# A change to a kernel

A Trainium2 kernel in raw Bass. Each change is traced through the code before it is run; then its result is given, and at the end why.

## The inputs

The reference program's inputs, by name, type and shape:

~~~text
x: float32 [8, 512, 256]
ctx_512: float32 [8, 1601, 128]
g_xattn: float32 [1]
g_ffn: float32 [1]
L0_xattn_Wk: float32 [256, 256]
L0_xattn_bk: float32 [256]
L0_xattn_Wq: float32 [256, 256]
L0_xattn_bq: float32 [256]
L0_xattn_Wv: float32 [256, 256]
L0_xattn_bv: float32 [256]
L0_xattn_Wck: float32 [128, 256]
L0_xattn_bck: float32 [256]
L0_xattn_Wcq: float32 [256, 256]
L0_xattn_bcq: float32 [256]
L0_xattn_Wcv: float32 [128, 256]
L0_xattn_bcv: float32 [256]
L0_xattn_Wp: float32 [256, 256]
L0_xattn_bp: float32 [256]
L0_ffn_router_W: float32 [2, 256, 6]
L0_ffn_router_b: float32 [2, 6]
L0_ffn_gate_bias: float32 [2, 6]
L0_ffn_exp_Wup: float32 [6, 256, 256]
L0_ffn_exp_bup: float32 [6, 256]
L0_ffn_exp_Wg: float32 [6, 256, 256]
L0_ffn_exp_bg: float32 [6, 256]
L0_ffn_exp_Wdown: float32 [6, 256, 256]
L0_ffn_exp_bdown: float32 [6, 256]
L0_ffn_share_Wup: float32 [256, 512]
L0_ffn_share_bup: float32 [512]
L0_ffn_share_Wg: float32 [256, 256]
L0_ffn_share_bg: float32 [256]
L0_ffn_share_Wdown: float32 [256, 256]
L0_ffn_share_bdown: float32 [256]
L0_ffn_norm_w: float32 [2, 256]
~~~

## The kernel

This version passes the check below. Parts that the changes do not touch are left out, as marked.

~~~python
from contextlib import ExitStack
import numpy as np
import concourse.bass as bass
import concourse.mybir as mybir
from concourse.alu_op_type import AluOpType as ALU
ACT = mybir.ActivationFunctionType
AX = mybir.AxisListType
F32, F32R, BF16 = mybir.dt.float32, mybir.dt.float32r, mybir.dt.bfloat16
P = 128
B, T, C = 8, 512, 256
H, D = 16, 16
TC, CC = 1601, 128
KC = C // P
QT = T // P
G = 4
NG = H // G
NI = B * NG
GC = G * D
NK = T + TC
CTXT = -(-TC // P)
NKT = QT + CTXT
LASTK = TC - (CTXT - 1) * P
TCE = TC + TC % 2
SCALE = 1.0 / float(np.sqrt(D))
NEG = -3.0e38
NE, NS, NL, IW = 6, 2, 2, 256
NX = NE + NS
LN_EPS, RMS_EPS = 1e-5, 1e-6
QPART = [0, 0, 1]
KPART = [0, 1, 0]
KROWS = D * len(QPART)
NKE = NK + NK % 2
def bcast(ap, n, axis):
    shape = list(ap.shape)
    shape[axis] = n
    return ap.to_broadcast(shape)
class Res:
    def __init__(self, nc, ctx, prefix):
        self.nc, self.ctx, self.prefix, self.spare, self.sems = nc, ctx, prefix, {}, []
    def sb(self, name, shape, dt=F32):
        return self.ctx.enter_context(self.nc.sbuf_tensor(self.prefix + name, shape, dt))
    def ps(self, name, shape, dt=F32):
        return self.ctx.enter_context(self.nc.psum_tensor(self.prefix + name, shape, dt))
    def sem(self, name):
        s = self.ctx.enter_context(self.nc.semaphore(self.prefix + name))
        self.sems.append(s)
        return s
    def prime(self, credit=()):
        extra = dict(credit)
        with self.nc.Block() as block:
            def share(k):
                def body(eng):
                    for s in self.sems[k::4]:
                        eng.sem_inc(s, 1 + extra.get(s.name, 0))
                return body
            for k, engine in enumerate((block.gpsimd, block.vector, block.scalar, block.sync)):
                engine(share(k))
    def carrier(self, eng):
        if id(eng) not in self.spare:
            self.spare[id(eng)] = self.sem(f"spare{len(self.spare)}")
        eng.sem_inc(self.spare[id(eng)], 1)
def mm3(pe, out, wH, wL, xH, xL, start, stop):
    pe.matmul(out, wL, xH, start=start, stop=False)
    pe.matmul(out, wH, xL, start=False, stop=False)
    return pe.matmul(out, wH, xH, start=False, stop=stop)
WRITES = ("q0", "q1", "k0", "k1", "c0", "c1", "v")
def written(tag, batches):
    return (64 if tag == "v" else 32) * batches + 1
class First:
    def __init__(self, r_):
        self.K, self.Q = r_.sb("K0", [P, 2, NKE], F32R), r_.sb("Q0", [P, 2, 2, T], F32R)
        self.vraw = r_.sb("vraw0", [P, NKT, GC])
        self.zero = r_.sb("zero", [64 - KROWS, 2, 2, T])
# ... lines 74 to 99 stand in the diff
        wraw = r_.sb("wraw", [P, 4, KC, C])
        craw = r_.sb("craw", [P, 2, C])
        wH, wL = r_.sb("wH", [P, 4, KC, C], F32R), r_.sb("wL", [P, 4, KC, C], F32R)
        cH, cL = r_.sb("cH", [P, 2, C], F32R), r_.sb("cL", [P, 2, C], F32R)
        bcol = r_.sb("bcol", [P, 4, KC])
        bvrow = r_.sb("bvrow", [P, 2, C])
        xin, xn = r_.sb("xin", [P, QT, C]), r_.sb("xn", [P, QT, C])
        st6, st2 = r_.sb("st6", [P, QT, 6]), r_.sb("st2", [P, QT, 2])
        var, rstd, expo = r_.sb("var", [P, QT]), r_.sb("rstd", [P, QT]), r_.sb("expo", [P, QT])
        xH, xL = r_.sb("xH", [P, KC, T], F32R), r_.sb("xL", [P, KC, T], F32R)
        ctxr = r_.sb("ctxr", [P, TCE])
        ctxH, ctxL = r_.sb("ctxH", [P, TCE], F32R), r_.sb("ctxL", [P, TCE], F32R)
        qpart = r_.sb("qpart", [P, 2, KC, 2 * T], F32R)
        kpart = r_.sb("kpart", [P, 2, KC, NK], F32R)
        vbuf = r_.sb("vbuf", [P, NG, NKT, GC])
        NBANK = 6
        acc = [r_.ps(f"acc{i}", [P, T]) for i in range(NBANK)]
        tps = [r_.ps(f"tps{c}", [P, T]) for c in range(KC)]
        s_w, s_wH, s_wL = r_.sem("w"), r_.sem("wH"), r_.sem("wL")
        s_x, s_c = r_.sem("x"), r_.sem("c")
        s_cst, s_ln, s_var, s_rstd, s_xn = (r_.sem(n) for n in ("cst", "ln", "var", "rstd", "xn"))
        s_T, s_xH, s_xL = r_.sem("T"), r_.sem("xH"), r_.sem("xL")
        s_ctxH, s_ctxL = r_.sem("ctxH"), r_.sem("ctxL")
        s_out, s_h, s_fin = (r_.sem(n) for n in ("out", "h", "fin"))
        s_wr = first.s_wr
        r_.sems += s_wr.values()
        CH = [402, 400, 400, 400]
        outs = [("q", 0, 0, "q0"), ("q", 1, 0, "q0"), ("q", 0, 1, "q1"), ("q", 1, 1, "q1"),
                ("k", 2, 0, "k0"), ("k", 2, 1, "k1"), ("vs", 0), ("vs", 2)]
        NSELF = len(outs)
        for cg in range(KC):
            at = 0
            for n in CH:
                outs.append(("c", at, cg, f"c{cg}", n))
                at += n
        outs += [("vc", t) for t in range(0, CTXT, 2)]
        NO = len(outs)
        split = [k for k, o in enumerate(outs) if o[0] in "qkc"]
        rank = {k: j for j, k in enumerate(split)}
        NSP = len(split)
        def parts(o):
            if o[0] == "q":
                return qpart, o[2], o[1] * T, T, bcol[:, o[1], o[2]:o[2] + 1]
            if o[0] == "k":
                return kpart, o[2], 0, T, bcol[:, 2, o[2]:o[2] + 1]
            n = min(o[4], TC - o[1])
            return kpart, o[2], T + o[1], n, bcol[:, 3, o[2]:o[2] + 1]
        def writes(tag):
            return [k for k in split if outs[k][3] == tag]
        r_.prime({s_fin.name: NO})
        with nc.Block() as block:
            @block.sync
            def _(sp):
                sp.dma_start(xin[:, :, :], a["x"][0].rearrange("(t p) c -> p t c", p=P)).then_inc(s_x, 16)
                for n, w in enumerate(("Wq", "Wcq", "Wk", "Wv")):
                    sp.dma_start(wraw[:, n], a[w].rearrange("(k p) n -> p k n", p=P)).then_inc(s_w, 16)
                for n, w in enumerate(("Wck", "Wcv")):
                    sp.dma_start(craw[:, n], a[w]).then_inc(s_w, 16)
                sp.dma_start(bcol[:, :, :], a["bcol"]).then_inc(s_w, 16)
                for n, w in enumerate(("bv", "bcv")):
                    sp.dma_start(bvrow[:, n], a[w].rearrange("(o c) -> o c", o=1).to_broadcast([P, C])).then_inc(s_w, 16)
                sp.dma_start(ctxr[:, 0:TC], a["ctxT"][0]).then_inc(s_c, 16)
                def write(b, tag):
                    ks = writes(tag)
                    tile, cg, c0, _, _ = parts(outs[ks[0]])
                    n = sum(parts(outs[k])[3] for k in ks)
                    sp.wait_ge(s_fin, NO * (b + 1) + ks[-1] + 2)
                    for part in range(2):
                        dst = QS if tile is qpart else KS
                        row = dst[part].rearrange("(b r) c -> b r c", b=B)[bass.ds(b, 1), cg * P:(cg + 1) * P, c0:c0 + n]
                        sp.dma_start(row.rearrange("o r c -> (o r) c"), tile[:, part, cg, c0:c0 + n].bitcast(F32)).then_inc(s_wr[tag], 16)
                def load_x(n):
                    sp.wait_ge(s_xn, QT * n + 1)
                    sp.dma_start(xin[:, :, :], a["x"][bass.ds(n, 1)].rearrange("o (t p) c -> p (o t) c", p=P)).then_inc(s_x, 16)
                def body(b, more, more2):
                    if more:
                        sp.wait_ge(s_ctxL, b + 2)
                        sp.wait_ge(s_ctxH, b + 2)
                        sp.dma_start(ctxr[:, 0:TC], a["ctxT"][bass.ds(b + 1, 1)].rearrange("o c t -> (o c) t")).then_inc(s_c, 16)
                    for tag in ("q0", "q1", "k0", "k1", "c0", "c1"):
                        write(b, tag)
                        if tag == "q1" and more2:
                            load_x(b + 2)
                    sp.wait_ge(s_fin, NO * (b + 2) + 1)
                    for g in range(NG):
                        dst = VS.rearrange("(b g) p t c -> b g p t c", b=B)[bass.ds(b, 1), g]
                        sp.dma_start(dst.rearrange("o p t c -> (o p) t c"), vbuf[:, g]).then_inc(s_wr["v"], 16)
                load_x(1)
                with sp.Fori(0, B - 2) as b:
# ... lines 189 to 206 stand in the diff
                dve.wait_ge(s_wH, 7)
                for n in range(4):
                    dve.tensor_tensor(wL[:, n], wraw[:, n], wH[:, n].bitcast(F32), ALU.subtract).then_inc(s_wL, 1)
                for n in range(2):
                    dve.tensor_tensor(cL[:, n], craw[:, n], cH[:, n].bitcast(F32), ALU.subtract).then_inc(s_wL, 1)
                def statistics(n):
                    dve.wait_ge(s_x, 16 * (n + 1) + 1)
                    for t in range(QT):
                        dve.bn_stats(st6[:, t, :], xin[:, t, :]).then_inc(s_ln, 1)
                    dve.wait_ge(s_ln, 2 * QT * n + QT + 1)
                    r_.carrier(dve)
                    for t in range(QT):
                        dve.bn_aggr(st2[:, t, :], st6[:, t, :]).then_inc(s_ln, 1)
                    dve.wait_ge(s_ln, 2 * QT * (n + 1) + 1)
                    dve.tensor_scalar(var[:, :], st2[:, :, 1], LN_EPS, None, ALU.add).then_inc(s_var, 1)
                def normalise(n):
                    dve.wait_ge(s_rstd, n + 2)
                    dve.wait_ge(s_T, KC * n + 1)
                    for t in range(QT):
                        dve.tensor_scalar(xn[:, t, :], xin[:, t, :], st2[:, t, 0:1], rstd[:, t:t + 1],
                                          ALU.subtract, ALU.mult).then_inc(s_xn, 1)
                def x_low(n):
                    for c in range(KC):
                        dve.wait_ge(s_xH, KC * n + c + 2)
                        dve.tensor_tensor(xL[:, c, :], tps[c][:, :], xH[:, c, :].bitcast(F32), ALU.subtract).then_inc(s_xL, 1)
                def ctx_low(n):
                    dve.wait_ge(s_ctxH, n + 2)
                    dve.tensor_tensor(ctxL[:, :], ctxr[:, :], ctxH[:, :].bitcast(F32), ALU.subtract).then_inc(s_ctxL, 1)
                def body(b, more):
                    for k, o in enumerate(outs):
                        bank = acc[k % NBANK]
                        if k == 1 and more:
                            statistics(b + 1)
                        if k == 4 and more:
                            normalise(b + 1)
                        if k == NSELF + 1 and more:
                            x_low(b + 1)
                        if k in rank:
                            tile, cg, c0, n, bias = parts(o)
                            dve.wait_ge(s_h, b * NSP + rank[k] + 2)
                            dve.scalar_tensor_tensor(tile[:, 1, cg, c0:c0 + n], bank[:, 0:n], bias,
                                                     tile[:, 0, cg, c0:c0 + n].bitcast(F32), ALU.add, ALU.subtract
                                                     ).then_inc(s_fin, 1)
                            continue
                        dve.wait_ge(s_out, b * NO + k + 2)
                        if o == ("vs", 0):
                            dve.wait_ge(s_wr["v"], 64 * b + 1)
                        kind, t = o
                        row = 0 if kind == "vs" else 1
                        for i in range(2):
                            tt = t + i
                            if kind == "vc" and tt >= CTXT:
                                continue
                            rows = LASTK if kind == "vc" and tt == CTXT - 1 else P
                            slot = tt if kind == "vs" else QT + tt
                            ins = dve.tensor_tensor(vbuf[0:rows, :, slot, :],
                                                    bank[0:rows, i * C:(i + 1) * C].rearrange("p (g c) -> p g c", g=NG),
                                                    bvrow[0:rows, row, :].rearrange("p (g c) -> p g c", g=NG), ALU.add)
                        ins.then_inc(s_fin, 1)
                    if more:
                        ctx_low(b + 1)
                statistics(0)
                normalise(0)
                x_low(0)
                ctx_low(0)
                with dve.Fori(0, B - 1) as b:
                    body(b, True)
                body(B - 1, False)
            @block.scalar
            def _(act):
                act.wait_ge(s_w, 16 * 9 + 1)
                for n in range(4):
                    act.activation(wH[:, n], wraw[:, n], ACT.Copy).then_inc(s_wH, 1)
                for n in range(2):
                    act.activation(cH[:, n], craw[:, n], ACT.Copy).then_inc(s_wH, 1)
                def x_high(n):
                    act.wait_ge(s_out, (NO * n if isinstance(n, int) and n == 0 else NO * (n - 1) + NSELF) + 1)
                    for c in range(KC):
                        act.wait_ge(s_T, KC * n + c + 2)
                        act.activation(xH[:, c, :], tps[c][:, :], ACT.Copy).then_inc(s_xH, 1)
                def ctx_high(n):
                    act.wait_ge(s_c, 16 * (n + 1) + 1)
                    act.wait_ge(s_cst, 4)
                    act.wait_ge(s_out, NO * n + 1)
                    act.activation(ctxH[:, :], ctxr[:, :], ACT.Copy).then_inc(s_ctxH, 1)
                def body(b, more):
                    seen = set()
                    for k, o in enumerate(outs):
                        if k == NSELF and more:
                            x_high(b + 1)
                        if k not in rank:
                            continue
                        tile, cg, c0, n, bias = parts(o)
                        if o[3] not in seen:
                            act.wait_ge(s_wr[o[3]], 32 * b + 1)
                            seen.add(o[3])
                        act.wait_ge(s_out, b * NO + k + 2)
                        act.activation(tile[:, 0, cg, c0:c0 + n], acc[k % NBANK][:, 0:n], ACT.Identity,
                                       bias=bias, scale=1.0).then_inc(s_h, 1)
                    if more:
                        ctx_high(b + 1)
                x_high(0)
                ctx_high(0)
# ... lines 310 to 315 stand in the diff
                    pe.wait_ge(s_xn, QT * (n + 1) + 1)
                    pe.wait_ge(s_xL, KC * n + 1)
                    for c in range(KC):
                        for t in range(QT):
                            ins = pe.transpose(tps[c][:, t * P:(t + 1) * P], xn[:, t, c * P:(c + 1) * P], idf[:, :])
                        ins.then_inc(s_T, 1)
                def body(b, more):
                    for k, o in enumerate(outs):
                        if k == NSELF and more:
                            transpose_x(b + 1)
                        bank = acc[k % NBANK]
                        if k == 0:
                            pe.wait_ge(s_xL, KC * (b + 1) + 1)
                        if k == NSELF:
                            pe.wait_ge(s_ctxL, b + 2)
                        prev = k - NBANK if k >= NBANK else max(i for i in range(NO) if i % NBANK == k) - NO
                        pe.wait_ge(s_fin, NO * (b + 1) + prev + 2)
                        if o[0] in "qk":
                            w, cg = o[1], o[2]
                            for c in range(KC):
                                cols = slice(cg * P, (cg + 1) * P)
                                ins = mm3(pe, bank[:, :], wH[:, w, c, cols], wL[:, w, c, cols], xH[:, c, :], xL[:, c, :],
                                          c == 0, c == KC - 1)
                        elif o[0] == "vs":
                            for i in range(2):
                                tok = slice((o[1] + i) * P, (o[1] + i + 1) * P)
                                for c in range(KC):
                                    ins = mm3(pe, bank[:, i * C:(i + 1) * C], xH[:, c, tok], xL[:, c, tok],
                                              wH[:, 3, c, :], wL[:, 3, c, :], c == 0, c == KC - 1)
                        elif o[0] == "c":
                            cols = slice(o[2] * P, (o[2] + 1) * P)
                            at, n = o[1], o[4]
                            ins = mm3(pe, bank[:, 0:n], cH[:, 0, cols], cL[:, 0, cols], ctxH[:, at:at + n],
                                      ctxL[:, at:at + n], True, True)
                        else:
                            for i in range(2):
                                tt = o[1] + i
                                if tt >= CTXT:
                                    continue
                                rows = LASTK if tt == CTXT - 1 else P
                                tok = slice(tt * P, tt * P + rows)
                                ins = mm3(pe, bank[0:rows, i * C:(i + 1) * C], ctxH[:, tok], ctxL[:, tok],
                                          cH[:, 1, :], cL[:, 1, :], True, True)
                        ins.then_inc(s_out, 1)
                pe.wait_ge(s_wL, 7)
                transpose_x(0)
                with pe.Fori(0, B - 1) as b:
                    body(b, True)
                body(B - 1, False)
def stage_attend(nc, a, QS, KS, VS, YS, XS, XR, idf, idm, mqm, first):
    with ExitStack() as ctx:
        r_ = Res(nc, ctx, "at_")
        NU, NP, NB = 3, 3, 3
        K = [first.K] + [r_.sb(f"K{u}", [P, 2, NKE], F32R) for u in range(1, NU)]
        Q = [first.Q] + [r_.sb(f"Q{u}", [P, 2, 2, T], F32R) for u in range(1, NU)]
        vraw = [first.vraw, r_.sb("vraw1", [P, NKT, GC])]
        V = [r_.sb(f"V{u}", [P, NKT, G, 2 * D]) for u in range(2)]
        Pt = [r_.sb(f"P{u}", [P, G, T]) for u in range(NP)]
        zero, part, mx = first.zero, first.part, first.mx
        sh = [r_.sb(f"sh{k}", [G * QT, 2, P], F32R) for k in range(2)]
        O = [r_.sb(f"O{k}", [P, T]) for k in range(2)]
        den = r_.sb("den", [P, 2, QT, G])
        yk = [r_.sb(f"y{k}", [P, QT, G, D]) for k in range(2)]
        ysum = [r_.sb(f"ysum{u}", [P, QT, GC]) for u in range(2)]
        ST = [r_.ps(f"ST{i}", [P, T]) for i in range(NB)]
        R = [r_.ps(f"R{i}", [P, 2, T]) for i in range(2)]
        OP = r_.ps("OP", [P, T])
        s_ld = [r_.sem(f"ld{u}") for u in range(NU)]
        s_vld = [r_.sem(f"vld{u}") for u in range(2)]
        s_yst = [r_.sem(f"yst{u}") for u in range(2)]
        s_shd = [r_.sem(f"shd{k}") for k in range(2)]
        s_xs, s_xr, s_one = r_.sem("xs"), r_.sem("xr"), r_.sem("one")
        (s_v, s_st, s_ex, s_msk, s_av, s_fill, s_drain, s_oe, s_ya, s_pm, s_sr, s_rc) = (
            r_.sem(n) for n in ("v", "st", "ex", "msk", "av", "fill", "drain", "oe", "ya", "pm", "sr", "rc"))
        SELF, CROSS = 0, 1
        LAST = NKT - 1
        NST = NKT * G
        LOADS = 20
        XC = 402
        XOFF = [0, 400, 800, TC - XC]
# ... lines 396 to 412 left out
        def item_events(n):
            nxt = n + 1 < NI
# ... lines 415 to 444 left out
        for n in range(NI):
            events += item_events(n)
        events += [("AV", NI - 1, LAST, halves(LAST)[-1]), ("OUT", NI - 1, SELF)]
# ... lines 448 to 452 left out
        with nc.Block() as block:
            @block.sync
            def _(sp):
                def load(n):
                    u = n % NU
                    if n >= NU:
                        sp.wait_ge(s_st, NST * (n - NU + 1))
                    for r in range(3):
                        if r == 2 and n < NU:
                            sp.wait_ge(s_one, 2 * n + 2)
                        for h in range(2):
                            rows = slice(64 * h + r * D, 64 * h + (r + 1) * D)
                            sp.dma_start(K[u][rows, :, 0:NK].bitcast(F32),
                                         KS[KPART[r]].rearrange("(i p h d) c -> i h d p c", i=NI, p=2, h=2)[n, h]
                                         ).then_inc(s_ld[u], 16)
                            for kind in range(2):
                                q = QS[QPART[r]].rearrange("(i p h d) (k c) -> i h k d p c", i=NI, p=2, h=2, k=2)
                                sp.dma_start(Q[u][rows, kind].bitcast(F32), q[n, h, kind]).then_inc(s_ld[u], 16)
                    for h in range(2):
                        sp.dma_start(Q[u][64 * h + KROWS:64 * h + 64, :, :, :].bitcast(F32), zero[:, :, :, :]).then_inc(s_ld[u], 16)
                def load_values(n):
                    if n >= 2:
                        sp.wait_ge(s_v, n - 1)
                    sp.dma_start(vraw[n % 2][:, :, :], VS[n]).then_inc(s_vld[n % 2], 16)
                def shift_rows(n, kind):
                    sp.wait_ge(s_drain, slot["SHIFT", n, kind] + 1)
                    for h in range(2):
                        for r in range(2):
                            row = 64 * h + KROWS + r
                            sp.dma_start(Q[n % NU][row:row + 1, kind].bitcast(F32),
                                         sh[kind][2 * QT * h:2 * QT * (h + 1), r].bitcast(F32)).then_inc(s_shd[kind], 16)
# ... lines 484 to 486 left out
                for n in WRITES:
                    sp.wait_ge(first.s_wr[n], written(n, B))
                load(1)
                load_values(1)
                shift_rows(0, CROSS)
                def clear(n):
                    for dst in XS:
                        blocks = dst.shape[0] // P
                        for b in range(n, blocks, NI):
                            sp.dma_start(dst[b * P:(b + 1) * P, :].rearrange("(q r) c -> q (r c)", q=64 - KROWS),
                                         zero[:, :, :, :].rearrange("r k p c -> r (k p c)")).then_inc(s_xs, 16)
                for n in range(NI):
                    if n + 2 < NI:
                        load(n + 2)
                        load_values(n + 2)
                    clear(n)
# ... lines 503 to 509 left out
                    if n + 1 < NI:
                        shift_rows(n + 1, CROSS)
                store(NI - 1)
                for u in range(2):
                    sp.wait_ge(s_yst[u], 16 * (NI // 2))
# ... lines 515 to 517 left out
            def _(pool):
                for n in WRITES:
                    pool.wait_ge(first.s_wr[n], written(n, B))
                for u in range(2):
                    pool.memset(V[u][:, :, :, D:2 * D], 1.0).then_inc(s_one, 1)
                def ones(n):
                    for h in range(2):
                        pool.wait_ge(s_one, 2 * n + h)
                        pool.memset(K[n][64 * h + 32:64 * h + 64, :, :].bitcast(F32), 1.0).then_inc(s_one, 1)
                    pool.wait_ge(s_one, 2 * n + 2)
                def values(n):
                    if n == 0:
                        pool.wait_ge(first.s_vld, 16)
                    else:
                        pool.wait_ge(s_vld[n % 2], 16 * ((n + 1) // 2))
                    if n >= 2:
                        pool.wait_ge(s_av, av_done[n - 2, LAST])
                    pool.tensor_copy(V[n % 2][:, :, :, 0:D],
                                     vraw[n % 2][:, :, :].rearrange("p t (h d) -> p t h d", h=G)).then_inc(s_v, 1)
# ... lines 537 to 540 left out
                for n in range(NI):
                    if n + 1 < NI:
# ... lines 543 to 556 left out
            def _(dve):
# ... lines 558 to 569 left out
                def shift_parts(n, kind, k, buf):
                    t, out = buf[0:G * QT, 0, 0:P], sh[kind]
                    if n == 0 and kind == CROSS:
                        for w in WRITES:
                            dve.wait_ge(first.s_wr[w], written(w, B))
                    if n >= 1:
                        dve.wait_ge(s_shd[kind], 64 * n)
                    dve.tensor_scalar(out[:, 0], t, -1.0, None, ALU.mult).then_inc(s_sr, 1)
                    dve.wait_ge(s_sr, 2 * n + (2 if kind == SELF else 1))
                    dve.scalar_tensor_tensor(out[:, 1], t, -1.0, out[:, 0].bitcast(F32), ALU.mult, ALU.subtract
                                             ).then_inc(s_drain, 1)
                def output(n, kind, buf):
                    t = buf[:, 0, :].rearrange("p (q h e) -> p q h e", q=QT, h=G)
                    dve.reciprocal(den[:, kind], t[:, :, :, D]).then_inc(s_rc, 1)
                    dve.wait_ge(s_rc, 2 * n + (2 if kind == SELF else 1))
                    if n >= 1:
                        dve.wait_ge(s_ya, n)
                    dk = bcast(den[:, kind].rearrange("p q (h o) -> p (q h) o", o=1), D, 2)
                    dve.tensor_tensor(yk[kind][:, :, :, :].rearrange("p q h d -> p (q h) d"),
                                      t[:, :, :, 0:D].rearrange("p q h d -> p (q h) d"), dk, ALU.mult
                                      ).then_inc(s_drain, 1)
                for e in events:
# ... lines 592 to 594 left out
                    dve.wait_ge(s_fill, k + 1)
# ... lines 596 to 602 left out
            def _(act):
                def exp(n, s, h):
                    rows, c0 = st_rows(s), st_cols(s)
# ... lines 606 to 608 left out
                    act.activation(Pt[(NKT * n + s) % NP][0:rows, h, c0:T], ST[(NST * n + s * G + h) % NB][0:rows, c0:T],
# ... lines 610 to 617 left out
            def _(pe):
                def max_tile(n, m, buf):
                    u = n % NU
                    if mtiles[m][0] == "s":
                        _, p, q = mtiles[m]
                        w = (q + 1) * P
                        for h in range(2):
                            r0 = 64 * h
                            pe.matmul(buf[:, h, 0:w], Q[u][r0:r0 + 64, SELF, p, q * P:w], K[u][r0:r0 + 64, p, 0:w],
# ... lines 627 to 635 left out
                    for h in range(2):
                        r0 = 64 * h
                        ins = pe.matmul(buf[:, h, 0:XC], Q[u][r0:r0 + 64, CROSS, p, q * P:(q + 1) * P],
                                        K[u][r0:r0 + 64, p, at:at + XC], start=True, stop=True)
                    return ins
                def scores(n, s, h):
                    kind, rows, c0 = kind_of(s), st_rows(s), st_cols(s)
                    if h == 0 and s in (0, CTXT):
                        pe.wait_ge(s_shd[kind], 64 * (n + 1))
                    keys = slice(key_tile(s) * P, key_tile(s) * P + rows)
                    p, half, t = h // 2, slice(64 * (h % 2), 64 * (h % 2) + 64), NST * n + s * G + h
                    if t >= NB:
                        pe.wait_ge(s_ex, t - NB + 1)
                    pe.matmul(ST[t % NB][0:rows, c0:T], K[n % NU][half, p, keys], Q[n % NU][half, kind, p, c0:T],
                              start=True, stop=True).then_inc(s_st, 1)
                def values(n, s, cols):
                    rows, at, masked = st_rows(s), slice(*cols), cols == halves(s)[-1]
# ... lines 653 to 661 left out
                    for h in range(G):
                        ins = pe.matmul(OP[32 * h:32 * h + 2 * D, at], V[n % 2][0:rows, key_tile(s), h, :],
                                        Pt[(NKT * n + s) % NP][0:rows, h, at],
# ... lines 665 to 667 left out
                for e in events:
# ... lines 669 to 679 left out
                    if e[0] == "MAX":
                        if e[2] == 0:
                            if n == 0:
                                pe.wait_ge(first.s_ld, 16 * LOADS)
                            else:
                                pe.wait_ge(s_ld[n % NU], 16 * LOADS * (n // NU + (n % NU > 0)))
# ... lines 686 to 696 left out
                    ins.then_inc(s_fill, 1)
class Router:
    def __init__(self, r_):
# ... lines 700 to 713 left out
        self.cnt, self.first = (r_.sb(n, [P, NE]) for n in ("cnt", "first"))
# ... lines 715 to 729 left out
    def logits(self, pe, r, q, xH, xL):
        for t in range(QT):
            tok = slice(t * P, (t + 1) * P)
# ... lines 733 to 793 left out
    def positions(self, dve, r, i, bank):
        h, HT, NBK, s_gate = r % 2, self.HT, self.NBK, self.s_gate
        row = lambda t, n: t.rearrange("p (o e) -> p o e", o=1).to_broadcast([t.shape[0], n, t.shape[1]])
        eq, rank, first = self.eq[:, :, :], self.rank, self.first
# ... lines 798 to 810 left out
        elif i == 4:
            ins = dve.tensor_reduce(first[:, :], self.lt6[:, :, :], AX.X, ALU.add)
        elif i == 5:
            ins = dve.tensor_tensor(eq, rank[:, 0:HT, :], row(first[:, :], HT), ALU.add)
# ... lines 815 to 820 left out
        elif i == 10:
            ins = dve.tensor_tensor(self.bcmp[:, :, :], self.blk[0:1, :].rearrange("p (b o) -> p b o", o=1
                                                                                  ).to_broadcast([1, NBK, NE - 1]),
                                    row(first[0:1, 1:NE], NBK), ALU.is_ge)
# ... lines 825 to 833 left out
def stage_mix(nc, a, YS, X1S, XS, XR, w, BR, SEL, R, tg, idf):
    with ExitStack() as ctx:
# ... lines 836 to 859 left out
        s_raw, s_rows, s_bc, s_br = (r_.sem(n) for n in ("raw", "rows", "bc", "br"))
# ... lines 861 to 881 left out
        with nc.Block() as block:
# ... lines 883 to 921 left out
            def _(pool):
# ... lines 923 to 927 left out
                def add_bias(b):
                    rows = XR[:, QT * b:QT * (b + 1), :]
                    pool.tensor_tensor(rows, rows, bcast(bp[:, :].rearrange("p (o c) -> p o c", o=1), QT, 1), ALU.add
# ... lines 931 to 947 left out
                for h in range(NB3 // 32):
                    pool.wait_ge(s_pool, done + h)
                    rows = SEL[32 * h:32 * h + 32, :, :]
                    pool.affine_select(out=rows, in_=rows, compare_op=ALU.is_equal, fill=0.0, base=0,
# ... lines 952 to 966 left out
            def _(dve):
                dve.wait_ge(s_wH, 1)
                dve.tensor_tensor(wL[:, :, :], wraw[:, :, :], wH[:, :, :].bitcast(F32), ALU.subtract).then_inc(s_wL, 1)
                for e in events:
# ... lines 971 to 1027 left out
                    elif e[0] == "BC":
# ... lines 1029 to 1035 left out
                        for n in range(1, 3):
                            for h in range(n, 3):
                                rows = slice(32 * h, 32 * h + 32)
                                whole = raw[rows, :, :].rearrange("p r c -> p (r c)")
                                dve.tensor_tensor(whole, whole, BR[rows, :], ALU.subtract).then_inc(s_br, 1)
                                dve.wait_ge(s_br, done + 1)
                                dve.tensor_copy(BR[rows, :], whole).then_inc(s_br, 1)
# ... lines 1043 to 1100 left out
            def _(pe):
                for e in events:
# ... lines 1103 to 1132 left out
                    elif e[0] == "O":
# ... lines 1134 to 1139 left out
                        for t in range(QT):
                            tok = slice(t * P, (t + 1) * P)
# ... lines 1142 to 1175 left out
def stage_experts(nc, a, XR, X1S, XS, RS, w, BR, SEL, R, tg, out, idf):
    with ExitStack() as ctx:
# ... lines 1178 to 1288 left out
        r, then = NR - 1, {}
# ... lines 1290 to 1352 left out
        with nc.Block() as block:
# ... lines 1354 to 1567 left out
            def _(pe):
# ... lines 1569 to 1585 left out
                for e in events:
# ... lines 1587 to 1608 left out
                    elif e[0] == "U":
# ... lines 1610 to 1613 left out
                        cols = slice(c * P, (c + 1) * P)
# ... lines 1615 to 1619 left out
                    elif e[0] == "S":
                        _, pid, t = e
                        tok = slice(t * P, (t + 1) * P)
# ... lines 1623 to 1671 left out
def stage_constants(nc, a, idf, idm, mqm, tg, graw):
    with ExitStack() as ctx:
        r_ = Res(nc, ctx, "co_")
        s_g, s_m = r_.sem("g"), r_.sem("m")
        with nc.Block() as block:
# ... lines 1677 to 1681 left out
            def _(pool):
# ... lines 1683 to 1688 left out
                for h in range(2):
                    rows = slice(64 * h, 64 * h + 64)
                    for j in range(2):
                        for t, op, fill in ((idm, ALU.is_equal, 0.0), (mqm, ALU.is_ge, NEG)):
                            pool.wait_ge(s_m, done)
                            pool.affine_select(out=t[rows, j, :], in_=t[rows, j, :], compare_op=op, fill=fill, base=64 * j,
# ... lines 1695 to 1700 left out
def build(nc, a, out):
    QS = nc.dram_tensor("q_parts", [2, NI * GC, 2 * T], F32).ap()
    KS = nc.dram_tensor("k_parts", [2, NI * GC, NK], F32).ap()
    VS = nc.dram_tensor("v_items", [NI, P, NKT, GC], F32).ap()
# ... lines 1705 to 1710 left out
    with ExitStack() as ctx:
# ... lines 1712 to 1716 left out
        XR = r_.sb("XR", [P, B * QT, C])
        with ExitStack() as held:
            first = First(Res(nc, held, "f_"))
            stage_project(nc, a, QS, KS, VS, idf, first)
            stage_attend(nc, a, QS, KS, VS, YS, XS, XR, idf, idm, mqm, first)
        w = {n: r_.sb(n, [P, NX, KC, 2, IW], F32R) for n in ("WH", "WL")}
        w.update({n: r_.sb(n, [P, NE + 1, KC, C], F32R) for n in ("dH", "dL")})
        w.update(bu=r_.sb("bu", [P, NX, KC]), bc=r_.sb("bc", [P, NX, KC]))
        BR, SEL = r_.sb("BR", [96, 3 * C], BF16), r_.sb("SEL", [96, NE + 1, P], BF16)
# ... lines 1726 to 1737 left out
    d.update(x=f("x"), ctxT=f("ctx_512").transpose(0, 2, 1), g_xattn=f("g_xattn"), g_ffn=f("g_ffn"),
             Wup=up, WupT=up.transpose(0, 2, 1), Wg=shared("exp_Wg", "share_Wg"), Wd=shared("exp_Wdown", "share_Wdown"),
             bup=cols(bup).transpose(2, 0, 1), bg=cols(shared("exp_bg", "share_bg")).transpose(2, 0, 1),
             bur=ffn("exp_bup"), bd=np.concatenate([ffn("exp_bdown"), ffn("share_bdown")[None]]),
             router_W=ffn("router_W").reshape(NL, KC, P, NE).transpose(2, 0, 1, 3), router_b=ffn("router_b"), gate_bias=ffn("gate_bias"), norm_w=ffn("norm_w"))
    return {n: np.ascontiguousarray(v) for n, v in d.items()}
def kernel(**inputs):
# ... lines 1745 to 1748 left out
    aps = {n: nc.dram_tensor("in_" + n, v.shape, mybir.dt.from_np(v.dtype), kind="ExternalInput").ap()
           for n, v in arrays.items()}
    out = nc.dram_tensor("out", (B, T, C), F32, kind="ExternalOutput").ap()
# ... lines 1752 to 1754 left out
~~~

## The check

Each version is built for the chip and then run in the instruction-level simulator with its race detector on. The run must end, and the outputs must be finite and agree with the reference within bounds. A version can fail by a data race, a semaphore race, a deadlock, NaN or inf, wrong values, a read of memory that it has not written, or a refusal by the build. The simulator fills memory that was never written with NaN and refuses most reads of bytes that still belong to an earlier tile.

## Change 1, to the kernel above

~~~diff
--- before.py
+++ after.py
@@ -74,26 +74,28 @@
         self.part, self.mx = r_.sb("part", [P, 2, 2, QT, 4]), r_.sb("mx", [P, 2, 2, 2, QT])
         self.s_ld, self.s_vld, self.s_fill = r_.sem("ld0"), r_.sem("vld0"), r_.sem("fill0")
         self.s_wr = {n: r_.sem("wr_" + n) for n in WRITES}
-    def load(self, pool, QS, KS, VS):
+    def clear(self, pool):
         pool.memset(self.zero[:, :, :, :], 0.0).then_inc(self.s_fill, 1)
         for h in range(2):
             pool.wait_ge(self.s_fill, h + 1)
             pool.memset(self.K[64 * h + 32:64 * h + 64, :, :].bitcast(F32), 1.0).then_inc(self.s_fill, 1)
         pool.wait_ge(self.s_fill, 3)
-        for h in range(2):
-            pool.dma_start(self.Q[64 * h + KROWS:64 * h + 64, :, :, :].bitcast(F32), self.zero[:, :, :, :]
-                           ).then_inc(self.s_ld, 16)
+    def load(self, eng, h, QS, KS):
+        eng.wait_ge(self.s_fill, 3)
         for n in WRITES:
-            pool.wait_ge(self.s_wr[n], written(n, 1))
-        for h in range(2):
-            for r in range(3):
-                rows = slice(64 * h + r * D, 64 * h + (r + 1) * D)
-                pool.dma_start(self.K[rows, :, 0:NK].bitcast(F32),
-                               KS[KPART[r]].rearrange("(i p h d) c -> i h d p c", i=NI, p=2, h=2)[0, h]).then_inc(self.s_ld, 16)
-                q = QS[QPART[r]].rearrange("(i p h d) (k c) -> i h k d p c", i=NI, p=2, h=2, k=2)
-                for kind in range(2):
-                    pool.dma_start(self.Q[rows, kind].bitcast(F32), q[0, h, kind]).then_inc(self.s_ld, 16)
-        pool.dma_start(self.vraw[:, :, :], VS[0]).then_inc(self.s_vld, 16)
+            if n != "v":
+                eng.wait_ge(self.s_wr[n], written(n, 1))
+        eng.dma_start(self.Q[64 * h + KROWS:64 * h + 64, :, :, :].bitcast(F32), self.zero[:, :, :, :]).then_inc(self.s_ld, 16)
+        for r in range(3):
+            rows = slice(64 * h + r * D, 64 * h + (r + 1) * D)
+            eng.dma_start(self.K[rows, :, 0:NK].bitcast(F32),
+                          KS[KPART[r]].rearrange("(i p h d) c -> i h d p c", i=NI, p=2, h=2)[0, h]).then_inc(self.s_ld, 16)
+            q = QS[QPART[r]].rearrange("(i p h d) (k c) -> i h k d p c", i=NI, p=2, h=2, k=2)
+            for kind in range(2):
+                eng.dma_start(self.Q[rows, kind].bitcast(F32), q[0, h, kind]).then_inc(self.s_ld, 16)
+    def load_values(self, eng, VS):
+        eng.wait_ge(self.s_wr["v"], written("v", 1))
+        eng.dma_start(self.vraw[:, :, :], VS[0]).then_inc(self.s_vld, 16)
 def stage_project(nc, a, QS, KS, VS, idf, first):
     with ExitStack() as ctx:
         r_ = Res(nc, ctx, "pj_")
@@ -189,18 +191,20 @@
                     body(b, True, True)
                 body(B - 2, True, False)
                 body(B - 1, False, False)
+                first.load(sp, 1, QS, KS)
+                first.load_values(sp, VS)
             @block.gpsimd
             def _(pool):
                 pool.memset(expo[:, :], -0.5).then_inc(s_cst, 1)
                 pool.memset(ctxr[:, TC:TCE], 0.0).then_inc(s_cst, 1)
                 pool.memset(vbuf[:, :, NKT - 1, :], 0.0).then_inc(s_cst, 1)
+                first.clear(pool)
                 def power(n):
                     pool.wait_ge(s_cst, 4)
                     pool.wait_ge(s_var, n + 2)
                     pool.tensor_tensor(rstd[:, :], var[:, :], expo[:, :], ALU.pow).then_inc(s_rstd, 1)
                 for n in range(B):
                     power(n)
-                first.load(pool, QS, KS, VS)
             @block.vector
             def _(dve):
                 dve.wait_ge(s_cst, 4)
@@ -310,6 +314,7 @@
                 with act.Fori(0, B - 1) as b:
                     body(b, True)
                 body(B - 1, False)
+                first.load(act, 0, QS, KS)
             @block.tensor
             def _(pe):
                 def transpose_x(n):
~~~

### Trace

1. Diff inventory, in order.
   - `First.load(pool, ...)` is split three ways. `clear(pool)` holds the memsets of `zero` and `K` rows 32..63 and 96..127, counted on `s_fill`. `load(eng, h, QS, KS)` holds one half's Q and K DMAs on `s_ld`. `load_values(eng, VS)` holds the `vraw` DMA on `s_vld`.
   - `load` gains `eng.wait_ge(self.s_fill, 3)` and skips the wait for tag "v".
   - SP in `stage_project` gains `first.load(sp, 1, QS, KS)` and `first.load_values(sp, VS)` after its last body.
   - Pool calls `first.clear(pool)` before the `power` loop and drops the old load at its end.
   - ACT gains `first.load(act, 0, QS, KS)` after its last body.
   - No PSUM bank, tile or semaphore is added or resized.

2. Where does `s_fill` start? `First` builds it with `Res(nc, held, "f_")`. The project stage primes its own semaphores plus `r_.sems += s_wr.values()`, so `s_wr` begins at 1 and `s_fill`, `s_ld` and `s_vld` stay at 0. The memset of `zero` makes `s_fill` 1. For h=0, the wait is for 1 and the K memset gives 2. For h=1, the wait is for 2 and the memset gives 3. The closing wait is for 3. SP and ACT wait for 3, which needs all three increments, and they come from one engine in a chain. No partial set satisfies it.

3. Can the early memsets hit bytes someone else uses? `K`, `Q` and `zero` come from the `held` stack entered before `stage_project`, so they are disjoint from every `pj_` tensor. Nothing printed in the project stage touches them except the load itself. The memsets need no project data. Pool then reaches `power(0)` later than before, but `power` waits only on `s_cst` and `s_var`, and neither depends on the loads. The three `s_cst` increments still precede `clear`, so `s_cst` still reaches 4 from its primed 1.

4. K rows 32..47 are written twice: ones by Pool, then the r=2 DMA. With h=1, r=2 the rows are 96..111, inside memset range 96..127. Is the order kept now that a different engine issues the DMA? Both SP and ACT pass `eng.wait_ge(self.s_fill, 3)` before any `dma_start`. The increments sit on the memsets themselves, and the Trainium skill's GPSIMD Engine Reference states that a write's completion means the data has landed in SBUF. The same wait covers the DMA that reads `zero`. Closed.

5. Are all rows of Q and K still filled? For h=0 on ACT, Q rows 48..63 come from zero, and rows 0..15, 16..31 and 32..47 from QS parts 0, 0, 1. For h=1 on SP the same holds at 64..127. K rows 0..47 and 64..111 come from KS, and rows 48..63 and 112..127 keep ones. The final padding column 2113 of K rows below 32 is unwritten as before; the printed CROSS reads stop at `T + 1199 + 402` = 2113 exclusive, so it is not touched by them. Every byte loaded earlier is still loaded.

6. Count on `s_ld`. Each half issues 1 zero DMA and 3 × (1 + 2) = 9 others, ten in all. Two halves give 20, hence 320. PE waits `first.s_ld, 16 * LOADS` = 320. Now two queues add to one semaphore, and the Trainium skill's DMA page warns that an intermediate count shared by DMAs in flight says nothing. Does any wait use an intermediate value? The only printed wait is 320, the full total, so every DMA from both queues must have landed. `s_vld` takes 16 from one DMA, and Pool waits for 16.

7. Is DRAM data present when read? Item 0 is rows 0..63 of QS and KS, batch 0, cg 0. Tags q0, k0 and c0 write them, two DMAs each, so `s_wr` = 1 + 32 = 33 = `written(tag, 1)`. Could batch 1's DMAs help meet 33 before batch 0 lands? ACT in batch 1 waits `s_wr[o[3]], 32 * b + 1` = 33 before overwriting the tile; SP issues batch 1's writes only after `s_fin`, which follows `s_h` from that ACT work. So batch 1's increments cannot begin before batch 0's are complete. A middle trip, b=3, waits for 97; the last, b=7, for 225. By its tail ACT has passed 225 on each tag, so its 33 is already met.

8. Dropping "v" from `load`: do the K or Q DMAs read VS? Of the DRAM tensors they read only `QS` and `KS`. `load_values` keeps `written("v", 1)` = 65, one batch of four DMAs plus the priming. DVE waits `64 * b + 1` before refilling `vbuf`, giving 65 at b=1, so v increments from different batches do not mix either.

9. Can the new waits hang? SP's load sits after its batch 7 writes, so all the increments ACT or SP wants are already issued or independent of it. ACT's load follows `body(B - 1, False)`; its last act increment `s_h` is already issued, so DVE, and through it SP's `s_fin` wait, can proceed. `clear` on Pool waits only on its own increments. No cycle.

10. Are the DMAs legal on SP and ACT? The skill's DMA page gives hardware generation to exactly these two engines and excludes cast and accumulate. Every pair is F32 on both sides, the Q and K tiles through `bitcast(F32)`, with shapes such as [16, 2, 2113] and [16, 2, 512] matching, no transpose. Per-engine descriptor counts are in the tens, far from 65,535. SP issues the same forms in `stage_attend`'s `load(n)`.

11. Loads stay in flight past the Block. Do they meet reused memory? They touch only `first` tensors and DRAM. `shift_rows(0, CROSS)` writes Q0 rows 48, 49, 112, 113, which the zero DMAs also write. It waits `s_drain`, produced by DVE after `s_fill` from PE, and PE's first MAX waits for 320. A WAW across two queues, closed by that chain. `load(3)` into K0 waits `s_st`, which follows the same PE wait.

12. Pool no longer ends the project block behind `written(n, 1)`. Does attend's Pool rely on that? It starts with `pool.wait_ge(first.s_wr[n], written(n, B))` for every tag before `memset(V[u]...)`, which is stronger. `values(0)` waits for `first.s_vld` before reading `vraw`.

13. Weighing: nothing found fails. The riskiest new access is the pair of Q0/K0 loads spread over two queues with Pool's memsets beneath. It is closed by `eng.wait_ge(self.s_fill, 3)` ahead of the DMAs and by the full 320 at PE behind them. Left-out lines of the attend stage could hold another user of `first.s_ld`, though none is printed. The forecast is that the version passes.

Verdict before the run: it passes the check (chance of passing: 90 in 100).

### Result

The version passed the check. It also gave the right result on a Trainium2 chip.

## Why change 1 passed

A near version failed with a data race:

~~~text
RaceCondition: Serialization hazard (Pool instruction with Q7 core 0 writing SBUF partitions 96-111 then Pool instruction with Q7 core 6 writing SBUF partitions 96-111): the earlier instruction is Pool instruction #23 and engine Pool is only synchronized with Pool instructions through #22 when the current instruction issues; two Q7 cores both reading, or both writing, the same 16 SBUF partitions at the same time can corrupt data and hang the Pool engine (seen on trn2 hardware). Make the Pool engine wait for the earlier instruction's completion before it issues the current one.
Earlier instruction:
[cut]
~~~

From that version to this one:

~~~diff
--- before.py
+++ after.py
@@ -80,4 +80,5 @@
             pool.wait_ge(self.s_fill, h + 1)
             pool.memset(self.K[64 * h + 32:64 * h + 64, :, :].bitcast(F32), 1.0).then_inc(self.s_fill, 1)
+        pool.wait_ge(self.s_fill, 3)
     def load(self, eng, h, QS, KS):
         eng.wait_ge(self.s_fill, 3)
~~~

The tightest place is on Pool, where `first.clear(pool)` now stands directly before `power(0)`. The last memset in `clear` writes K partitions 96 to 127. Its start partition is 96, so Q7 core 0 writes 96 to 111. `power(0)` then writes `rstd[:, :]` over 128 partitions from start 0, so core 6 owns 96 to 111. Its own waits, `s_cst` 4 and `s_var` 2, count no `s_fill` increment, so neither proves that the memset has finished.

The line that keeps it right is the closing `pool.wait_ge(self.s_fill, 3)` in `clear`, since the third increment rides on that memset. The near version differs only by lacking this line, and its message reports core 0 then core 6 writing 96 to 111, with Pool synchronized only through #22. That #23 is the h=1 memset and the later one `power(0)` is likely, as the message names no source line.

The deciding rule comes from the message: Pool must wait for completion before another core writes the same 16 partitions. The GPSIMD page agrees that consecutive Pool instructions are no barrier between cores. SP's and ACT's own wait for 3 did not help, because it holds back their queues and not Pool's. In the kernel before the change the same wait stood between the memsets and Pool's DMAs, and `power` ran before them.

The trace in hindsight. The forecast was right. The pass rested mainly on steps 4, 6 and 7: the `s_fill` wait ahead of the DMAs, ten DMAs per half giving 320, and 33 on each write tag; those recount correctly. The real danger was missed. Step 2 recites the closing wait for 3 but only as a semaphore count, and step 3 compares memory and `power`'s waits without asking which Q7 cores write partitions 96 to 111. Step 13 ranks the two-queue loads riskiest, while the near run points to Pool. The run reports no fault over the left-out attend lines doubted there, and the chip result was right too.

To carry over. A wait for that same count on SP or ACT does not order Pool.
